# A change to a kernel

A Trainium2 kernel in raw Bass. Each change is traced through the code before it is run; then its result is given, and at the end why.

## The inputs

From the reference program:

~~~python
kernel_name = 'mk_conv_attn_hybrid_d2_conv_nhwc384_r4_77bb5d'
~~~

The reference program's inputs, by name, type and shape:

~~~text
x: float32 [8, 32, 32, 96]
L0_conv_Wg: float32 [96, 8]
L0_conv_bg: float32 [8]
L0_conv_W1: float32 [8, 96, 384]
L0_conv_b1: float32 [8, 384]
L0_conv_W2: float32 [8, 384, 96]
L0_conv_b2: float32 [8, 96]
L1_attn_w_attn: float32 [288, 96]
L1_attn_b_attn: float32 [288]
L1_attn_w_proj: float32 [96, 96]
L1_attn_b_proj: float32 [96]
L1_ffn_gate_w: float32 [96, 4]
L1_ffn_gate_b: float32 [4]
L1_ffn_w1: float32 [4, 96, 384]
L1_ffn_b1: float32 [4, 384]
L1_ffn_w2: float32 [4, 384, 96]
L1_ffn_b2: float32 [4, 96]
~~~

## The kernel

This version passes the check below. Parts that the changes do not touch are left out, as marked.

~~~python
from collections import namedtuple
from contextlib import ExitStack
import concourse.bass as bass
from concourse import mybir
F32 = mybir.dt.float32
F16 = mybir.dt.float16
BF16 = mybir.dt.bfloat16
I32 = mybir.dt.int32
U32 = mybir.dt.uint32
ALU = mybir.AluOpType
ACT = mybir.ActivationFunctionType
AX = mybir.AxisListType.X
P = 128
NIMG, T, D = 8, 1024, 96
TT = T // P
CH = 512
NC = T // CH
TC = CH // P
HID = 384
HT = HID // P
EA, EC = 8, 4
NE = EA + EC
H, HD = 6, 16
TR = 3
ONE = D
WS = 64.0
MS = 256.0
MROW = 96
NEG = -1.0e30
GA, GC = NC * EA, NC * EC
MAXU = H * (TC + 2 * TC)
W1_PARTS = NE // 2
STEPS = 2 * (TC + 2 * TC)
SU = STEPS * TR
FIRST_LOOP = 3
HB = 3
ZEROS = 8
SLOTS_A, SLOTS_C = TC * GA, TC * (GC + 1)
class Count:
    def __init__(self):
        self.k = 0
    def value(self, times=1, plus=0):
        return self.k * times + plus
class Image:
    def __init__(self, it, off):
        self.it, self.off = it, off
    def value(self, per, k):
        return self.it * per + (self.off * per + k)
def wait(eng, sem, value):
# ... lines 50 to 64 stand in the diff
CHORES = {
    "x_load":       (1, 0),
    "x_turn":       (1, 1),
    "gn_stats":     (1, 0),
    "gn_mean":      (1, 1),
    "gn_spread":    (1, 1),
    "gn_apply":     (1, 0),
    "logits_a":     (1, 1),
    "exp_a":        (1, 0),
# ... lines 74 to 76 left out
    "ln1":          (0, 0),
    "ln1_apply":    (0, 0),
    "x1_turn":      (0, 1),
    "qk":           (0, 1),
    "val":          (-1, 1),
    "keep_x1":      (-1, 0),
    "max":          (-1, 0),
    "maxima":       (-1, 1),
    "sum_inverse":  (-2, 0),
    "normalise_y":  (-2, 0),
    "project":      (-2, 1),
    "ln2":          (-2, 0),
    "ln2_apply":    (-2, 0),
    "x2_turn":      (-2, 1),
    "logits_c":     (-2, 1),
    "exp_c":        (-2, 0),
    "route_c":      (-2, 0),
    "gates_c":      (-2, 1),
    "bias_c":       (-2, 1),
    "store":        (-2, 0),
# ... lines 97 to 103 left out
def placed(*items):
    at = {}
    for slot, chore, unit, *off in items:
        at.setdefault(slot, []).append((chore, unit, off[0] if off else CHORES[chore][0]))
    return at
def maxima_at(first, last, n0, n1):
    return [(slot, "max", n0 + k) for slot, ks in spread(n1 - n0, range(first, last + 1)).items() for k in ks]
VALUES = [(0, "val", 0), (2, "val", 1)]
TO_X2 = [(4, "sum_inverse", 0), (16, "normalise_y", 0), (17, "normalise_y", 1), (19, "project", 0),
         (21, "project", 1), (22, "ln2", 0), (23, "ln2", 1)]
KEEP = [(22, "keep_x1", 0)]
# ... lines 115 to 122 stand in the diff
FRONT = [(1, "x1_turn", 0), (3, "x1_turn", 1), (5, "qk", 0), (7, "qk", 1), (12, "qk", 2), (14, "qk", 3)]
SOFT = placed((0, "exp_a", 0), (0, "route_a", 0), (1, "route_a", 1), (2, "route_a", 2), (4, "store", 0),
              (10, "gates_a", 0), (20, "bias_a", 0), (22, "bias_a", 1), *FRONT)
MAX_A = 56
def schedule(it):
    if isinstance(it, int) and it == 0:
        first = [(0, "split_w2", 0), (1, "route_a", 0, 0), (1, "route_a", 1, 0), (1, "route_a", 2, 0),
                 (2, "split_w1", 1), (3, "gates_a", 0, 0), (4, "bias_a", 0, 0), (5, "bias_a", 1, 0),
                 (6, "split_w2", 1), (7, "x_load", 0)]
        first += [(8 + 2 * n, ("split_w1", "split_w2")[n % 2], 2 + n // 2) for n in range(2 * W1_PARTS - 4)]
        first += [(25 + n, "turn_watt", n) for n in range(3)] + [(29 + n, "turn_wp", n) for n in range(2)]
        first += [(32 + 2 * n, "zero", n) for n in range(ZEROS)]
        return placed(*first, *GN), placed((0, "gn_apply", 0)), placed()
    if isinstance(it, int) and it == 1:
        first = [(0, "logits_a", 0, 0), (0, "exp_a", 0, 0), (1, "route_a", 0, 0), (1, "route_a", 1, 0),
                 (2, "route_a", 2, 0), (4, "gates_a", 0, 0), (5, "bias_a", 0, 0), (6, "bias_a", 1, 0),
                 (7, "ln1", 0, -1), (8, "ln1", 1, -1), (8, "x_load", 0), (11, "ln1_apply", 0, -1),
                 (12, "ln1_apply", 1, -1)]
        first += [(14 + 2 * n, "x1_turn", n, -1) for n in range(NC)] + [(18 + 2 * n, "qk", n, -1) for n in range(2 * NC)]
# ... lines 142 to 167 stand in the diff
                   *maxima_at(3, SLOTS_A - 1, 0, MAX_A)),
            placed(*beside_c, *maxima_at(7, 24, MAX_A, MAXU), (26, "maxima", 0)), SOFT)
PROLOGUE = ["split_gate", "x_turn", "x_turn", "gn_stats", "gn_mean", "gn_spread", "split_w1", "gn_apply", "logits_a",
            "exp_a"]
def chores(it, phase, slot):
# ... lines 173 to 188 stand in the diff
        before = m.k
        chore(name, unit, b)
        m.k = before + CHORES[name][1]
def prologue(m, chore):
    for n, name in enumerate(PROLOGUE):
        run_chores(m, chore, [(name, n - 1 if name == "x_turn" else 0, Image(0, 0))])
MAX_UNITS = [(h, i, part) for h in range(H) for i in range(TT) for part in range(1 if i < TC else 2)]
SOFT_STEPS = [(t, c, j) for t in range(2) for c in range(NC) for j in range(TC * (c + 1))]
DIAGONAL = [n for n, (t, c, j) in enumerate(SOFT_STEPS) if j >= TC * c]
def build(nc, x, cWg, cbg, cW1, cb1, cW2, cb2, w_attn, b_attn, w_proj, b_proj,
          fWg, fbg, fW1, fb1, fW2, fb2, out):
    nc.disable_value_cache = True
    with ExitStack() as ctx:
# ... lines 202 to 222 left out
        group = sb("group", [D, D])
# ... lines 224 to 228 left out
        gst = sb("gst", [D, NC, 6])
# ... lines 230 to 235 left out
        xah = sb("xah", [ONE + 1, T], F16)
        xal = sb("xal", [ONE + 1, T], F16)
        acc = sb("acc", [P, TT, D])
# ... lines 239 to 242 left out
        class Routing:
            def __init__(self, n):
# ... lines 245 to 250 left out
                self.first = sb(f"first{n}", [P, TT, 8])
                self.second = sb(f"second{n}", [P, TT, 8])
# ... lines 253 to 281 left out
        xch = sb("xch", [ONE + 1, T], F16)
        xcl = sb("xcl", [ONE + 1, T], F16)
# ... lines 284 to 287 left out
        qs = sb("qs", [MROW + 2, H, T], F16)
        ks = sb("ks", [MROW + 2, H, T], F16)
        vaug = sb("vaug", [P, TT, H, 32])
        probs = sb("probs", [P, 3, TR, CH])
        qk_dram = nc.dram_tensor("qk_dram", (2, 2, D, T), F16, kind="Internal").ap()
        rsum_dram = nc.dram_tensor("rsum_dram", (H, T), F32, kind="Internal").ap()
        ps_u = [ctx.enter_context(nc.psum_tensor(f"ps_u{i}", [P, CH], F32)) for i in range(2)]
        ps_y = [ctx.enter_context(nc.psum_tensor(f"ps_y{i}", [P, CH], F32)) for i in range(2)]
# ... lines 296 to 303 stand in the diff
        wg_loaded, b2a_loaded, b2c_loaded = sem("wg_loaded"), sem("b2a_loaded"), sem("b2c_loaded")
        watt_loaded, wproj_loaded = sem("watt_loaded"), sem("wproj_loaded")
        w1_loaded = [sem(f"w1_loaded{i}") for i in range(W1_PARTS)]
        w2_loaded = [sem(f"w2_loaded{i}") for i in range(W1_PARTS)]
        zeroed = sem("zeroed")
        zeroed_late = sem("zeroed_late")
        consts = sem("consts")
        ident_ready = sem("ident_ready")
# ... lines 312 to 315 left out
        m_full, m_free = sem("m_full"), sem("m_free")
        up_full, h_ready = sem("up_full"), sem("h_ready")
        hl_ready = sem("hl_ready")
        y_full, y_free = sem("y_full"), sem("y_free")
        mx_full, mx_free = sem("mx_full"), sem("mx_free")
        s_full, p_ready = sem("s_full"), sem("p_ready")
        causal = sem("causal")
        pv_step = sem("pv_step")
        pv_free = sem("pv_free")
# ... lines 325 to 333 left out
        sub_c, exp_c, gates_c, gt_c = sem("sub_c"), sem("exp_c"), sem("gates_c"), sem("gt_c")
# ... lines 335 to 342 left out
        x2_ready, x1r_ready = sem("x2_ready"), sem("x1r_ready")
        xo_ready, out_done = sem("xo_ready"), sem("out_done")
        QK_DMAS = 2 * 3
        half = SU // 2
# ... lines 347 to 350 left out
        def _(sp):
            sp.dma_start(wg_raw[0:D, 0:EA], cWg).then_inc(wg_loaded, 16)
            sp.dma_start(wg_raw[D:D + 1, 0:EA], cbg.rearrange("(a e) -> a e", a=1)).then_inc(wg_loaded, 16)
            sp.dma_start(wg_raw[0:D, EA:NE], fWg).then_inc(wg_loaded, 16)
            sp.dma_start(wg_raw[D:D + 1, EA:NE], fbg.rearrange("(a e) -> a e", a=1)).then_inc(wg_loaded, 16)
            raw = w1_raw[:].rearrange("d (e f) -> d e f", e=NE)
            def load_w1(part):
                e = 2 * part
                w, b, e0 = (cW1, cb1, e) if e < EA else (fW1, fb1, e - EA)
# ... lines 360 to 363 left out
            def load_w2(part):
                e = 2 * part
                w, e0 = (cW2, e) if e < EA else (fW2, e - EA)
# ... lines 367 to 372 left out
            for t in range(TT):
                sp.dma_start(b2a[8 * t:8 * t + EA, t, :], cb2).then_inc(b2a_loaded, 16)
# ... lines 375 to 384 left out
            for t in range(TT):
                sp.dma_start(b2c[8 * t:8 * t + EC, t, :], fb2).then_inc(b2c_loaded, 16)
            sp.wait_ge(zeroed_late, 1)
            def keep_qk(s, b):
                wait(sp, qk_split, b.value(2, s + 1))
                for n, part in enumerate((qk_h, qk_l)):
                    sp.dma_start(qk_dram[n, s], part[:, s, :]).then_inc(qk_out, 16)
            def stack_qk(t, b):
                wait(sp, s_full, b.value(SU, (t - 1) * half))
                wait(sp, qk_out, b.value(64, 64))
                heads = slice(TR * t, TR * (t + 1))
                for s, (dst, parts) in enumerate(((qs, (0, 1, 0)), (ks, (0, 0, 1)))):
                    for n, part in enumerate(parts):
# ... lines 398 to 400 left out
            def stack_maxima(b):
                wait(sp, m_split, b.value(1, 1))
                for n, part in enumerate((mth, mtl)):
                    sp.dma_start(qs[MROW + n:MROW + n + 1, :, :].rearrange("a h (i q) -> a (h i) q", q=P),
                                 part[:]).then_inc(m_stacked, 16)
            def spread_sums(b):
                wait(sp, yt_ready, b.value(1, 1))
# ... lines 408 to 412 left out
                wait(sp, rsum_ready, b.value(1, 1))
                sp.dma_start(rsum_dram.rearrange("h (i q) -> (h i) q", q=P), rsum[:]).then_inc(rsum_out, 16)
                wait(sp, rsum_out, b.value(16, 16))
                for g in range(TR):
                    sp.dma_start(rb[32 * g:32 * g + 32, :, :], rsum_dram.rearrange("(t g) q -> g t q", g=TR)[g:g + 1]
                                 .partition_broadcast(32)).then_inc(rb_in, 16)
            def chore(name, k, b):
                if name == "qk" and k % NC == NC - 1:
                    keep_qk(k // NC, b)
                    if k // NC == 1:
                        for t in range(2):
# ... lines 424 to 431 stand in the diff
                for n in range(STEPS + 1):
                    for name, k, b in chores(it, 2, n):
                        chore(name, k, b)
                if attend:
                    spread_sums(Image(it, -1))
            walk(iteration)
        @block.gpsimd
        def _(pool):
# ... lines 440 to 445 left out
            g.memset(group[:], 1.0 / 3.0)
# ... lines 447 to 454 left out
            for tile, value in ((xah, 1.0), (xal, 0.0), (xbh, 1.0), (xbl, 0.0), (xch, 1.0), (xcl, 0.0)):
                g.memset(tile[ONE:ONE + 1, :], value)
            pool.drain()
            grouped = group[:].rearrange("p (a r) -> p a r", r=3)
# ... lines 459 to 469 left out
            def clear_future(n, b):
                pool.wait_ge(p_ready, b.value(SU, (n + 1) * TR))
# ... lines 472 to 485 left out
                g.tensor_tensor(dst, dst, power[:], ALU.pow)
                pool.drain()
                g.tensor_tensor(shift, shift, dst, ALU.mult).then_inc(done, 1)
            def chore(name, k, b):
                if name == "gn_spread":
                    rstd(grstd[:], gvar[:], gn_var, gn_rstd, b)
                if name == "ln1" and k == 1:
                    rstd_shift(rstd1[:], shift1[:], mv1, ln1_var, ln1_rstd, b)
# ... lines 494 to 501 stand in the diff
                            pool.wait_ge(h_ready, grp.value(HT, j + 1))
                            g.tensor_tensor(hidl[:, grp.k % HB, j, :], hid[:, j, :], hidh[:, grp.k % HB, j, :],
                                            ALU.subtract).then_inc(hl_ready, 1)
                        for name, k, b in chores(it, phase, slot):
                            chore(name, k, b)
                    if up:
                        grp.k += 1
                for n in range(STEPS + 1):
                    if attend and n in DIAGONAL:
                        clear_future(n, Image(it, -1))
                    for name, k, b in chores(it, 2, n):
                        chore(name, k, b)
            for name in PROLOGUE:
                chore(name, 0, Image(0, 0))
            walk(iteration)
        @block.tensor
        def _(pe):
# ... lines 519 to 521 left out
            def split(dst, wh, wl, xh, xl, moving_x):
                pairs = ((wh, xh), (wl, xh), (wh, xl))
                for n, (w, v) in enumerate(pairs):
                    a, b = (w, v) if moving_x else (v, w)
                    last = mm(dst, a, b, n == 0, n == 2)
                return last
            def shared():
                wait(pe, m_free, m.value())
                m.k += 1
            def turn(src, c):
                shared()
                for i in range(TC):
                    last = nc.tensor.transpose(ps_m[0:D, P * i:P * (i + 1)], src[:, TC * c + i, :], ident[:])
                last.then_inc(m_full, 1)
            def logits(xh, xl, e0, n):
                shared()
                for t in range(TT):
                    tok = slice(P * t, P * (t + 1))
                    last = split(ps_m[:, 8 * t:8 * t + n], wgh[:, e0:e0 + n], wgl[:, e0:e0 + n],
                                 xh[:, tok], xl[:, tok], False)
                last.then_inc(m_full, 1)
# ... lines 543 to 545 left out
                nc.tensor.transpose(ps_m[:, 0:P], r.gates[:].rearrange("p t e -> p (t e)"), ident[:]
                                    ).then_inc(m_full, 1)
            def bias2(r, b2, ready, b, c):
                pe.wait_ge(ready, b.value(1, 1))
                shared()
                mm(ps_m[:, 0:TC * D], r.gt[:],
                   b2[:, TC * c:TC * (c + 1), :].rearrange("p t d -> p (t d)")).then_inc(m_full, 1)
            def group_mean(part, b):
                pe.wait_ge(gn_in, b.value(2, part))
# ... lines 555 to 561 stand in the diff
                tok = slice(CH * c, CH * (c + 1))
                bank = ps_u[(HT * grp.k + j) % 2]
                split(bank[:], w1h[:, w], w1l[:, w], xh[:, tok], xl[:, tok], True).then_inc(up_full, 1)
            def second_layer(group, n, i):
                e = EA * group.moe + group.e
                out = ps_y[n % 2][:, D * i:D * (i + 1)]
                tok = slice(P * i, P * (i + 1))
                if i == 0:
                    pe.wait_ge(h_ready, HT * (n + 1))
                    wait(pe, y_free, n - 1)
                for j in range(HT):
                    for part in range(2):
                        mm(out, hidh[:, n % HB, j, tok], w2s[:, e * HT + j, part, :], j == 0 and part == 0, False)
                if i == 0:
                    pe.wait_ge(hl_ready, HT * (n + 1))
                for j in range(HT):
# ... lines 578 to 590 stand in the diff
                        pe.wait_ge(w1_ready, W1_PARTS)
                        pe.wait_ge(w2_ready, W1_PARTS)
                        pe.wait_ge(b2c_loaded, 16 * TT)
                        pe.wait_ge(consts, 1)
                        pe.wait_ge(watt_ready, 1)
                        pe.wait_ge(zeroed_late, 1)
                    for slot in slots:
                        j = slot % TC
                        if up and j < HT:
                            first_layer(it, up, j)
                        if older and j < 2:
                            second_layer(older, grp.k - 2, 2 + j)
                        if down and j >= 2:
# ... lines 604 to 611 stand in the diff
                            for i in (j - 2,) if up or j == 2 else (1, 2, 3):
                                second_layer(down, grp.k - 1, i)
                        run_chores(m, chore, chores(it, phase, slot))
                    older = down if up else None
                    if up:
                        grp.k += 1
            def qk(s, c, b):
                pe.wait_ge(xb_ready, b.value(NC, NC))
                w = slice(D * s, D * (s + 1))
# ... lines 621 to 623 left out
            def values(c):
                w = slice(2 * D, 3 * D)
                shared()
                for i in range(TC):
                    tok = slice(P * (TC * c + i), P * (TC * c + i + 1))
                    last = split(ps_m[:, D * i:D * (i + 1)], wqh[:, w], wql[:, w], xbh[:, tok], xbl[:, tok], False)
                last.then_inc(m_full, 1)
            def maximum(b, k):
                h, i, part = MAX_UNITS[k]
                if k == 0:
                    pe.wait_ge(qk_stacked[0], b.value(16 * QK_DMAS, 16 * QK_DMAS))
                    wait(pe, p_ready, b.value(SU, 0))
                if k == MAXU // 2:
                    pe.wait_ge(qk_stacked[1], b.value(16 * QK_DMAS, 16 * QK_DMAS))
                wait(pe, mx_free, b.value(MAXU, k - 2))
# ... lines 639 to 642 left out
                last = mm(bank[:, 0:w], qs[0:MROW, h, P * i:P * (i + 1)], ks[0:MROW, h, k0:k0 + w],
                          True, not diagonal)
                if diagonal:
                    last = mm(bank[:, w - P:w], identb[:], mask_q[:], False, True)
                last.then_inc(mx_full, 1)
# ... lines 648 to 651 left out
            def soft_scores(b, n):
# ... lines 653 to 655 left out
                for g in range(TR):
                    k = n * TR + g
                    if n == 0 and g == 0:
                        pe.wait_ge(m_stacked, b.value(32, 32))
                        pe.wait_ge(mx_free, b.value(MAXU, MAXU))
                    if k == len(ps_r):
                        pe.wait_ge(h_ready, grp.value(HT, 0))
                    if k >= len(soft_banks):
                        pe.wait_ge(p_ready, b.value(SU, k - len(soft_banks) + 1))
# ... lines 665 to 667 left out
            def soft_values(b, n):
# ... lines 669 to 674 left out
                else:
                    pe.wait_ge(p_ready, b.value(SU, (n + 1) * TR))
                if n == 0:
                    pe.wait_ge(v_ready, b.value(NC, NC))
                if j == 0:
                    wait(pe, pv_free, b.value(4, 2 * t + c - 1))
                for g in range(TR):
                    last = mm(ps_y[(2 * t + c) % 2][32 * g:32 * g + 32, off:off + w],
                              vaug[:, j, t * TR + g, :], probs[:, n % 3, g, 0:w],
                              j == 0, j == TC * (c + 1) - 1)
                last.then_inc(pv_step, 1)
            def softmax(it, b, attend, early):
                for n in range(STEPS + 2):
                    if n < STEPS and attend and not (early and n == 0):
                        soft_scores(b, n)
                    if n == 2 and attend:
                        wait(pe, y_free, grp.value())
                    if n > 1 and attend:
                        soft_values(b, n - 2)
                    run_chores(m, chore, chores(it, 2, n))
            def project(c):
                shared()
                for i in range(TC):
                    q = P * (TC * c + i)
                    for t in range(2):
                        last = mm(ps_m[:, D * i:D * (i + 1)], yt[:, t, q:q + P], wp[:, t, :], t == 0, t == 1)
                last.then_inc(m_full, 1)
            def chore(name, k, b):
# ... lines 703 to 706 left out
                if name in ("gn_mean", "gn_spread"):
                    if name == "gn_mean" and isinstance(b.value(1, 0), int) and b.value(1, 0) == 0:
                        pe.wait_ge(zeroed, 1)
                    group_mean(1 if name == "gn_mean" else 2, b)
                if name == "logits_a":
                    if isinstance(b.value(1, 0), int) and b.value(1, 0) == 0:
                        pe.wait_ge(wg_ready, 1)
                    pe.wait_ge(xt_free, b.value(1, 1))
                    logits(xah, xal, 0, EA)
# ... lines 716 to 719 left out
                if name == "x1_turn":
                    pe.wait_ge(xn1_ready, b.value(NC, k + 1))
                    turn(xn1, k)
                if name == "qk":
                    qk(k // NC, k % NC, b)
                if name == "val":
# ... lines 726 to 728 left out
                if name == "maxima":
                    maxima_turn(b)
                if name == "project":
                    pe.wait_ge(yn_ready, b.value(2, 2))
                    project(k)
                if name == "x2_turn":
                    pe.wait_ge(xn2_ready, b.value(NC, k + 1))
                    turn(xn2, k)
                if name == "logits_c":
                    pe.wait_ge(xc_ready, b.value(NC, NC))
                    logits(*operand_c(b), EA, EC)
                if name == "gates_c":
                    gates_turn(rc_, gates_c, b)
                if name == "bias_c":
                    bias2(rc_, b2c, gt_c, b, k)
                if name == "turn_watt":
                    if k == 0:
                        pe.wait_ge(watt_loaded, 32)
                    shared()
                    nc.tensor.transpose(ps_m[0:D, 0:D], watt[:, k, :], ident[0:D, 0:D]).then_inc(m_full, 1)
                if name == "turn_wp":
                    if k == 0:
                        pe.wait_ge(wproj_loaded, 48)
# ... lines 752 to 762 stand in the diff
            pe.wait_ge(b2a_loaded, 16 * TT)
            walk(iteration)
        @block.scalar
# ... lines 766 to 773 stand in the diff
                            act.wait_ge(up_full, grp.value(HT, j + 1))
                            if j == 0:
                                wait(act, y_full, grp.value(1, 1 - HB))
                            wait(act, hl_ready, grp.value(HT, j + 1 - HT))
                            bank = ps_u[(HT * grp.k + j) % 2]
                            a.activation(hid[:, j, :], bank[:], ACT.Gelu, scale=1.0 / WS)
                            a.activation(hidh[:, grp.k % HB, j, :], bank[:], ACT.Gelu, scale=1.0 / WS
                                         ).then_inc(h_ready, 1)
                        run_chores(m, chore, chores(it, phase, slot))
                    if up:
                        grp.k += 1
# ... lines 785 to 787 left out
            def ln_apply(dst, src, rstd, shift, got, ready, b, half):
                if half == 0:
                    act.wait_ge(got, b.value(1, 1))
                for t in range(TC * half, TC * (half + 1)):
                    last = a.activation(dst[:, t, :], src[:, t, :], ACT.Identity, bias=shift[:, t:t + 1],
                                        scale=rstd[:, t:t + 1])
                last.then_inc(ready, 1)
            def x_load(b):
                wait(act, acc_ready, b.value(1, 0))
                act.dma_start(xin[:], x_d[b.value(1, 0)]).then_inc(x_loaded, 16)
            def store(b):
                act.wait_ge(xo_ready, b.value(1, 1))
                act.dma_start(out_d[b.value(1, 0)], xo[:]).then_inc(out_done, 16)
            def softmax(it, b, attend):
                for n in range(STEPS + 1):
                    if attend and n < STEPS:
                        t, c, j = SOFT_STEPS[n]
                        w = CH * (c + 1) - max(CH * c, P * j)
                        if n < 3:
                            wait(act, pv_step, b.value(STEPS, 0))
                        else:
                            act.wait_ge(pv_step, b.value(STEPS, n - 2))
                        for g in range(TR):
                            k = n * TR + g
                            act.wait_ge(s_full, b.value(SU, k + 1))
                            a.activation(probs[:, n % 3, g, 0:w], soft_bank(k)[:, 0:w], ACT.Exp,
                                         scale=float(HD) ** -0.5).then_inc(p_ready, 1)
                    run_chores(m, chore, chores(it, 2, n))
            def chore(name, k, b):
                if name == "x_load":
                    x_load(b)
                if name == "x_turn":
                    if k == 0:
                        wait(act, xt_free, b.value(1, 0))
# ... lines 822 to 824 left out
                if name in ("x1_turn", "x2_turn", "qk"):
                    c = k % NC
                    high, unscale = {"x1_turn": (xbh[0:D, :], 1.0), "x2_turn": (operand_c(b)[0][0:D, :], 1.0),
                                     "qk": (qk_h[:, k // NC, :], 1.0 / WS)}[name]
                    if name == "x1_turn" and k == 0:
                        wait(act, v_ready, b.value(NC, 0))
                    if name == "qk" and k == 0:
                        wait(act, qk_out, b.value(64, 0))
# ... lines 833 to 836 left out
                if name == "ln1_apply":
                    ln_apply(xn1, x1, rstd1, shift1, ln1_rstd, xn1_ready, b, k)
                if name == "ln2_apply":
                    ln_apply(xn2, x2, rstd2, shift2, ln2_rstd, xn2_ready, b, k)
                if name == "exp_a":
                    exponentials(ra, sub_a, exp_a, EA, b)
                if name == "exp_c":
                    exponentials(rc_, sub_c, exp_c, EC, b)
                if name == "val":
                    if k == 0:
                        wait(act, pv_step, b.value(STEPS, 0))
                        if isinstance(b.value(1, 0), int) and b.value(1, 0) == 0:
# ... lines 849 to 851 left out
                    a.activation(vaug[:, TC * k:TC * (k + 1), :, 0:HD],
                                 ps_m[:, 0:TC * D].rearrange("p (t h d) -> p t h d", t=TC, h=H),
                                 ACT.Copy, scale=1.0 / WS)
                    act.drain().then_inc(m_free, 1)
                    act.nop().then_inc(v_ready, 1)
                if name == "keep_x1":
                    wait(act, x2_ready, b.value(1, 0))
                    act.wait_ge(ln1_var, b.value(1, 1))
# ... lines 860 to 867 stand in the diff
            walk(iteration)
            act.wait_ge(out_done, 16 * NIMG)
        @block.vector
        def _(dve):
            m, grp = Count(), Count()
            his = Count()
            v = nc.vector
            def split(hi, lo, src, scale):
# ... lines 876 to 888 left out
            def split_turned(xh, xl, c, ready):
                tok = slice(CH * c, CH * (c + 1))
                low_part(xl[0:D, tok], xh[0:D, tok], 1.0)
# ... lines 892 to 900 left out
            def top_two(r):
                for dst, n in ((r.first, 0), (r.second, 1)):
                    v.tensor_tensor(dst[:], expert[:], r.idx[:, :, n:n + 1].to_broadcast([P, TT, 8]), ALU.is_equal)
                dve.drain()
                v.tensor_tensor(r.first[:], r.first[:], r.second[:], ALU.add)
# ... lines 906 to 926 left out
            def combine(group, out):
                r, c, e = (ra, rc_)[group.moe], group.c, group.e
                dve.wait_ge(y_full, grp.value(1, 1))
                wait(dve, y_free, grp.value())
                for i in range(TC):
                    t = TC * c + i
                    last = v.scalar_tensor_tensor(out=out[:, t, :], in0=ps_y[grp.k % 2][:, D * i:D * (i + 1)],
                                                  scalar=r.gates[:, t, e:e + 1], in1=acc[:, t, :],
# ... lines 935 to 959 stand in the diff
                    v.bn_stats(st[:, t, :], src[:, t, :])
                dve.drain()
                for t in tiles:
                    v.bn_aggr(mv[:, t, :], st[:, t, :])
                if half == 1:
                    dve.drain().then_inc(ready, 1)
            def split_qk(s, c, b):
                if s == 0 and c == 0:
                    wait(dve, qk_out, b.value(64, 0))
                tok = slice(CH * c, CH * (c + 1))
                low_part(qk_l[:, s, tok], qk_h[:, s, tok], 1.0 / WS)
                if c == NC - 1:
                    dve.drain().then_inc(qk_split, 1)
            def maximum(b, k):
                h, i, part = MAX_UNITS[k]
                w = min(CH, P * (i + 1) - CH * part)
                if k == 0 and isinstance(b.value(1, 0), int) and b.value(1, 0) == 0:
                    dve.wait_ge(zeroed_late, 1)
                dve.wait_ge(mx_full, b.value(MAXU, k + 1))
                v.tensor_reduce(mpart[:, h, i, part:part + 1], ps_r[k % 3][:, 0:w], AX, ALU.max
                                ).then_inc(mx_free, 1)
            def maxima(b):
# ... lines 982 to 984 left out
                wait(dve, m_stacked, b.value(32, 0))
# ... lines 986 to 988 left out
            def softmax(it, b, attend):
                ends = {TC: 0, TC + 2 * TC: 1, TC + 3 * TC: 2, 2 * (TC + 2 * TC): 3}
                for n in range(STEPS + 2):
                    run_chores(m, chore, chores(it, 2, n))
                    if attend and n - 1 in ends:
                        t, c = ends[n - 1] // NC, ends[n - 1] % NC
                        dve.wait_ge(pv_step, b.value(STEPS, n - 1))
                        v.tensor_copy(yt[:, t, CH * c:CH * (c + 1)], ps_y[ends[n - 1] % 2][0:D, :]).then_inc(pv_free, 1)
                if attend:
                    dve.drain().then_inc(yt_ready, 1)
            def chore(name, k, b):
                tiles = slice(TC * k, TC * (k + 1))
# ... lines 1001 to 1036 left out
                if name == "gn_stats":
                    dve.wait_ge(m_free, m.value())
                    for c in range(NC):
# ... lines 1040 to 1054 left out
                if name == "gn_apply":
# ... lines 1056 to 1058 left out
                    v.tensor_copy(xah[0:D, :], xt[:])
                    dve.drain()
                    v.tensor_tensor(xal[0:D, :], xt[:], xah[0:D, :], ALU.subtract).then_inc(xt_free, 1)
                if name == "logits_a":
                    scores(ra, EA, sub_a)
# ... lines 1064 to 1067 left out
                if name == "route_a" and k == 2:
# ... lines 1069 to 1071 left out
                    v.tensor_tensor(ra.prob[:], ra.ex[:], ra.first[:], ALU.mult)
                    dve.drain()
                    normalise(ra, ra.gates[:, 0:TT, :], ra.prob[:], EA, 0.0, WS).then_inc(gates_a, 1)
                if name == "gates_a":
                    gates_out(ra, gt_a, b)
                if name == "bias_a":
                    shared()
                    v.tensor_tensor(acc[:, tiles, :], ps_m[:, 0:TC * D].rearrange("p (t d) -> p t d", t=TC),
                                    xin[:, tiles, :], ALU.add).then_inc(m_free, 1)
                    if k == NC - 1:
                        dve.drain().then_inc(acc_ready, 1)
                if name == "ln1":
                    dve.drain()
                    ln_stats(x1, mv1, ln1_var, k)
                if name == "x1_turn":
                    if k == 0:
                        wait(dve, v_ready, b.value(NC, 0))
                    split_turned(xbh, xbl, k, xb_ready)
                if name == "qk":
                    split_qk(k // NC, k % NC, b)
                if name == "max":
                    maximum(b, k)
                if name == "maxima":
                    maxima(b)
                if name == "sum_inverse":
                    wait(dve, rsum_out, b.value(16, 0))
                    dve.wait_ge(sums_in, b.value(16 * H, 16 * H))
                    v.reciprocal(rsum[:], sums[:]).then_inc(rsum_ready, 1)
                if name == "normalise_y":
                    dve.wait_ge(rb_in, b.value(16 * TR, 16 * TR))
                    v.tensor_tensor(yt[:, k, :], yt[:, k, :], rb[:, k, :], ALU.mult).then_inc(yn_ready, 1)
                if name == "project":
                    if k == 0:
                        dve.wait_ge(x1r_ready, b.value(1, 1))
                    shared()
                    v.tensor_tensor(x2[:, tiles, :], ps_m[:, 0:TC * D].rearrange("p (t d) -> p t d", t=TC),
                                    x1r[:, tiles, :], ALU.add).then_inc(m_free, 1)
                    if k == NC - 1:
                        dve.drain().then_inc(x2_ready, 1)
                if name == "ln2":
                    ln_stats(x2, mv2, ln2_var, k)
                if name == "x2_turn":
                    split_turned(*operand_c(b), k, xc_ready)
                if name == "logits_c":
                    scores(rc_, EC, sub_c)
                if name == "route_c" and k == 0:
                    dve.wait_ge(exp_c, b.value(1, 1))
                    normalise(rc_, rc_.prob[:, :, 0:EC], rc_.ex[:, :, 0:EC], EC, 0.0, 1.0)
                    dve.drain()
                if name == "route_c" and k == 1:
                    largest(rc_, rc_.prob)
                if name == "route_c" and k == 2:
                    largest_at(rc_, rc_.prob)
                if name == "route_c" and k == 3:
                    top_two(rc_)
                    dve.drain()
                    v.tensor_tensor(rc_.ex[:, :, 0:EC], rc_.prob[:, :, 0:EC], rc_.first[:, :, 0:EC], ALU.mult)
                    dve.drain()
                    normalise(rc_, rc_.gates[:, 0:TT, 0:EC], rc_.ex[:, :, 0:EC], EC, 1e-9, WS).then_inc(gates_c, 1)
                if name == "gates_c":
                    gates_out(rc_, gt_c, b)
                if name == "bias_c":
                    dve.drain()
# ... lines 1135 to 1144 stand in the diff
_INS = ['x', 'L0_conv_Wg', 'L0_conv_bg', 'L0_conv_W1', 'L0_conv_b1', 'L0_conv_W2', 'L0_conv_b2',
        'L1_attn_w_attn', 'L1_attn_b_attn', 'L1_attn_w_proj', 'L1_attn_b_proj',
        'L1_ffn_gate_w', 'L1_ffn_gate_b', 'L1_ffn_w1', 'L1_ffn_b1', 'L1_ffn_w2', 'L1_ffn_b2']
def kernel(**inputs):
    import numpy as _np
    import concourse.bacc as _bacc
    from concourse import mybir as _mybir
    from concourse.bass_utils import run_bass_kernel_spmd as _run
# ... lines 1153 to 1158 left out
    args.append(nc.dram_tensor("out_dram", (NIMG, 32, 32, D), _mybir.dt.float32, kind="ExternalOutput").ap())
# ... lines 1160 to 1162 left out
~~~

## The check

Each version is built for the chip and then run in the instruction-level simulator with its race detector on. The run must end, and the outputs must be finite and agree with the reference within bounds. A version can fail by a data race, a semaphore race, a deadlock, NaN or inf, wrong values, a read of memory that it has not written, or a refusal by the build. The simulator fills memory that was never written with NaN and refuses most reads of bytes that still belong to an earlier tile.

## Change 1, to the kernel above

~~~diff
--- before.py
+++ after.py
@@ -50,15 +50,8 @@
     if not isinstance(value, int) or value > 0:
         eng.wait_ge(sem, value)
 def walk(iteration):
-    for it in range(FIRST_LOOP):
-        iteration(it, True, it >= 1, it >= 2)
-    for it in range(FIRST_LOOP, NIMG):
-        iteration(it, True, True, True)
-    iteration(NIMG, False, True, False)
-    iteration(NIMG + 1, False, False, True)
-    iteration(NIMG + 2, False, False, True)
-def image_c(it):
-    return Image(it, -3 if isinstance(it, int) and it > NIMG else -2)
+    for it in range(NIMG + 2):
+        iteration(it, 1 <= it <= NIMG)
 def spread(n, slots):
     slots = list(slots)
     return {s: range(n * i // len(slots), n * (i + 1) // len(slots)) for i, s in enumerate(slots)}
@@ -115,8 +108,6 @@
 TO_C = [(27, "ln2_apply", 0), (28, "ln2_apply", 1), (31, "x2_turn", 0), (33, "x2_turn", 1), (35, "logits_c", 0),
         (37, "exp_c", 0)]
 ROUTE_C = [(38, "route_c", 0), (40, "route_c", 1), (42, "route_c", 2), (45, "route_c", 3), (48, "gates_c", 0)]
-ROUTE_C_LATE = [(0, "route_c", 0), (0, "route_c", 1), (1, "route_c", 2), (1, "route_c", 3), (4, "gates_c", 0),
-                (5, "bias_c", 0), (6, "bias_c", 1)]
 GN = [(39, "x_turn", 0), (42, "x_turn", 1), (54, "gn_stats", 0), (56, "gn_mean", 0), (61, "gn_spread", 0)]
 GN_LATE = [(0, "gn_apply", 0), (1, "ln1", 0), (1, "ln1", 1), (2, "logits_a", 0), (4, "ln1_apply", 0),
            (4, "ln1_apply", 1)]
@@ -142,26 +133,28 @@
         return (placed(*first, (26, "val", 0), (28, "val", 1), (29, "keep_x1", 0),
                        *maxima_at(32, SLOTS_A - 1, 0, MAXU), *GN),
                 placed(*GN_LATE, (3, "maxima", 0)), SOFT)
-    if isinstance(it, int) and it == NIMG:
-        return (placed(*VALUES, (16, "sum_inverse", 0), (34, "normalise_y", 0), (35, "normalise_y", 1),
-                       (37, "project", 0), (40, "project", 1), (41, "keep_x1", 0),
-                       *maxima_at(3, SLOTS_A - 1, 0, MAXU)),
-                placed((0, "maxima", 0)),
-                placed((0, "ln2", 0), (1, "ln2", 1), (4, "ln2_apply", 0), (5, "ln2_apply", 1), (6, "x2_turn", 0),
-                       (8, "x2_turn", 1), (11, "logits_c", 0), (12, "exp_c", 0), (13, "route_c", 0),
-                       (14, "route_c", 1), (15, "route_c", 2), (16, "route_c", 3), (21, "gates_c", 0)))
-    if isinstance(it, int) and it == NIMG + 1:
+    if it == NIMG - 1:
+        return (placed(*VALUES, *TO_X2, *KEEP, *TO_C, *ROUTE_C, *maxima_at(3, SLOTS_A - 1, 0, MAXU)),
+                placed((0, "maxima", 0), (0, "ln1", 0), (0, "ln1", 1), (1, "ln1_apply", 0), (1, "ln1_apply", 1)),
+                placed(*FRONT))
+    if it == NIMG:
         return (placed(),
-                placed((1, "bias_c", 0, -3), (4, "bias_c", 1, -3), (5, "sum_inverse", 0), (14, "normalise_y", 0),
-                       (15, "normalise_y", 1), (16, "project", 0), (18, "project", 1), (19, "ln2", 0),
-                       (20, "ln2", 1), (25, "ln2_apply", 0), (26, "ln2_apply", 1), (28, "x2_turn", 0),
-                       (30, "x2_turn", 1)),
-                placed((0, "store", 0, -3)))
-    if isinstance(it, int) and it == NIMG + 2:
+                placed((0, "val", 0), (1, "bias_c", 0, -3), (3, "val", 1), (4, "sum_inverse", 0), (6, "bias_c", 1, -3),
+                       (12, "normalise_y", 0), (13, "normalise_y", 1), (14, "project", 0), (16, "project", 1),
+                       (17, "ln2", 0), (18, "ln2", 1), (19, "keep_x1", 0), (22, "ln2_apply", 0), (23, "ln2_apply", 1),
+                       (25, "x2_turn", 0), (27, "x2_turn", 1), (29, "logits_c", 0), (31, "exp_c", 0),
+                       (33, "route_c", 0), (34, "route_c", 1), (35, "route_c", 2), (38, "route_c", 3),
+                       (39, "store", 0, -3), (39, "gates_c", 0), (40, "bias_c", 0), (44, "bias_c", 1),
+                       *maxima_at(2, 43, 0, MAXU), (45, "maxima", 0)),
+                placed())
+    if it == NIMG + 1:
         return (placed(),
-                placed((0, "logits_c", 0, -3), (0, "exp_c", 0, -3),
-                       *((slot, name, unit, -3) for slot, name, unit in ROUTE_C_LATE)),
-                placed((0, "store", 0, -3)))
+                placed((3, "sum_inverse", 0), (7, "normalise_y", 0), (8, "normalise_y", 1), (9, "project", 0),
+                       (10, "project", 1), (10, "ln2", 0), (11, "ln2", 1), (12, "ln2_apply", 0), (13, "ln2_apply", 1),
+                       (14, "x2_turn", 0), (15, "x2_turn", 1), (17, "logits_c", 0), (18, "exp_c", 0),
+                       (19, "route_c", 0), (20, "route_c", 1), (21, "route_c", 2), (22, "route_c", 3),
+                       (23, "store", 0, -3), (23, "gates_c", 0), (24, "bias_c", 0), (26, "bias_c", 1)),
+                placed((0, "store", 0)))
     beside_c = [(1, "bias_c", 0), (5, "ln1", 0), (6, "bias_c", 1), (6, "ln1", 1), (10, "ln1_apply", 0),
                 (11, "ln1_apply", 1), (13, "gn_apply", 0), (18, "logits_a", 0)]
     return (placed((1, "x_load", 0), *VALUES, *TO_X2, *KEEP, *TO_C, *ROUTE_C, *GN,
@@ -173,16 +166,26 @@
     for name, unit, off in schedule(it)[phase].get(slot, ()):
         if off is None or not isinstance(it, int) or 0 <= it + off < NIMG:
             yield name, unit, Image(it, off or 0)
-Group = namedtuple("Group", "moe c e")
-def rounds(moe_a, moe_c):
-    groups = [Group(0, c, e) for c in range(NC) for e in range(EA)] * moe_a
-    groups += [Group(1, c, e) for c in range(NC) for e in range(EC)] * moe_c
-    if not moe_a:
+Group = namedtuple("Group", "moe c e b")
+def groups_of(it):
+    def dense(b, cs):
+        return [Group(1, c, e, b) for c in cs for e in range(EC)]
+    first = [Group(0, c, e, it) for c in range(NC) for e in range(EA)] if it < NIMG else []
+    if it == NIMG:
+        return first, dense(NIMG - 3, range(NC)) + dense(NIMG - 2, (0,))
+    if it == NIMG + 1:
+        return first, dense(NIMG - 2, (1,)) + dense(NIMG - 1, range(NC))
+    return first, dense(it - 2, range(NC)) if 2 <= it < NIMG - 1 else []
+def rounds(it):
+    first, second = groups_of(it)
+    groups = first + second
+    if not first:
         yield None, None, 0, range(SLOTS_A)
-    for n, (up, down) in enumerate(zip(groups + [None], [None] + groups) if groups else ()):
-        phase, g = (0, n) if moe_a and n < GA + (not moe_c) else (1, n - GA * moe_a)
-        yield up, down, phase, range(TC * g, TC * (g + 1))
-    if not moe_c:
+    for n, (up, down) in enumerate(zip(groups + [None], [None] + groups)):
+        late = second and n >= len(first)
+        g = n - len(first) if late else n
+        yield up, down, 1 if late else 0, range(TC * g, TC * (g + 1))
+    if not second:
         yield None, None, 1, range(SLOTS_C)
 def run_chores(m, chore, some):
     for name, unit, b in some:
@@ -296,8 +299,7 @@
         ps_r = [ctx.enter_context(nc.psum_tensor(f"ps_r{i}", [P, CH], F32)) for i in range(3)]
         ps_m = ctx.enter_context(nc.psum_tensor("ps_m", [P, CH], F32))
         def operand_c(b):
-            last = isinstance(b.value(1, 0), int) and b.value(1, 0) == NIMG - 1
-            return (xah, xal) if last else (xch, xcl)
+            return (xah, xal) if b.value(1, 0) == NIMG - 2 else (xch, xcl)
         soft_banks = ps_r + ps_u
         def soft_bank(k):
             return soft_banks[k % len(soft_banks)]
@@ -424,8 +426,8 @@
                             stack_qk(t, b)
                 if name == "maxima":
                     stack_maxima(b)
-            def iteration(it, moe_a, attend, moe_c):
-                for _, _, phase, slots in rounds(moe_a, moe_c):
+            def iteration(it, attend):
+                for _, _, phase, slots in rounds(it):
                     for slot in slots:
                         for name, k, b in chores(it, phase, slot):
                             chore(name, k, b)
@@ -494,8 +496,8 @@
                 if name == "ln2" and k == 1:
                     rstd_shift(rstd2[:], shift2[:], mv2, ln2_var, ln2_rstd, b)
             grp = Count()
-            def iteration(it, moe_a, attend, moe_c):
-                for up, _, phase, slots in rounds(moe_a, moe_c):
+            def iteration(it, attend):
+                for up, _, phase, slots in rounds(it):
                     for slot in slots:
                         j = slot % TC
                         if up and j < HT:
@@ -555,7 +557,7 @@
                 shared()
                 mm(ps_m[0:D, 0:1], group[:], gmv[:, 0:1] if part == 1 else gspread[:]).then_inc(m_full, 1)
             def first_layer(it, group, j):
-                xh, xl = (xah, xal) if group.moe == 0 else operand_c(image_c(it))
+                xh, xl = (xah, xal) if group.moe == 0 else operand_c(Image(group.b, 0))
                 e, c = EA * group.moe + group.e, group.c
                 wait(pe, h_ready, grp.value(HT, j - 1))
                 w = slice((e * HT + j) * P, (e * HT + j + 1) * P)
@@ -578,13 +580,13 @@
                     last = mm(out, hidl[:, n % HB, j, tok], w2s[:, e * HT + j, 0, :], False, j == HT - 1)
                 if i == TC - 1:
                     last.then_inc(y_full, 1)
-            def moes(it, moe_a, moe_c, early):
+            def moes(it, early):
                 starts = isinstance(it, int) and it == 0
                 first = True
                 older = None
-                if moe_a:
+                if it < NIMG:
                     pe.wait_ge(xt_free, Image(it, 0).value(1, 1))
-                for up, down, phase, slots in rounds(moe_a, moe_c):
+                for up, down, phase, slots in rounds(it):
                     if starts and up and up.c == 0 and up.e % 2 == 0:
                         pe.wait_ge(w1_ready, up.e // 2 + 1)
                     if starts and phase == 1:
@@ -604,8 +606,7 @@
                             if j == 2 and early and not up:
                                 soft_scores(Image(it, -1), 0)
                             if first:
-                                if not (isinstance(it, int) and it > NIMG + 1):
-                                    wait(pe, pv_free, Image(it, -2).value(4, 4))
+                                wait(pe, pv_free, Image(it, -2).value(4, 4))
                                 first = False
                             if starts and j == 2 and down.c == 0 and down.e % 2 == 0:
                                 pe.wait_ge(w2_ready, down.e // 2 + 1)
@@ -752,11 +753,10 @@
                     shared()
                     nc.tensor.transpose(ps_m[0:D, 0:D], wpad[:, k, :, :].rearrange("o g d -> o (g d)"),
                                         ident[0:D, 0:D]).then_inc(m_full, 1)
-            def iteration(it, moe_a, attend, moe_c):
-                if not (isinstance(it, int) and it > NIMG + 1):
-                    wait(pe, p_ready, Image(it, -2).value(SU, SU))
-                early = moe_a and attend and moe_c
-                moes(it, moe_a, moe_c, early)
+            def iteration(it, attend):
+                wait(pe, p_ready, Image(it, -2).value(SU, SU))
+                early = attend and len(groups_of(it)[1]) > 0
+                moes(it, early)
                 softmax(it, Image(it, -1), attend, early)
             pe.wait_ge(ident_ready, 1)
             prologue(m, chore)
@@ -766,8 +766,8 @@
         def _(act):
             m, grp = Count(), Count()
             a = nc.scalar
-            def moes(it, moe_a, moe_c):
-                for up, _, phase, slots in rounds(moe_a, moe_c):
+            def moes(it):
+                for up, _, phase, slots in rounds(it):
                     for slot in slots:
                         j = slot % TC
                         if up and j < HT:
@@ -860,8 +860,8 @@
                     a.activation(x1r[:], x1[:], ACT.Copy).then_inc(x1r_ready, 1)
                 if name == "store":
                     store(b)
-            def iteration(it, moe_a, attend, moe_c):
-                moes(it, moe_a, moe_c)
+            def iteration(it, attend):
+                moes(it)
                 softmax(it, Image(it, -1), attend)
             x_load(Image(0, 0))
             prologue(m, chore)
@@ -935,25 +935,25 @@
                                                   op0=ALU.mult, op1=ALU.add)
                 last.then_inc(y_free, 1)
                 grp.k += 1
-            def combined(it, group):
+            def combined(group):
                 last = group.e == (EA, EC)[group.moe] - 1
                 if last and group.c == 0 and group.moe == 0:
-                    wait(dve, x1r_ready, Image(it, 0).value(1, 0))
+                    wait(dve, x1r_ready, group.b)
                 if last and group.c == 0 and group.moe == 1:
-                    wait(dve, out_done, image_c(it).value(16, 0))
+                    wait(dve, out_done, 16 * group.b)
                 combine(group, (x1, xo)[group.moe] if last else acc)
-            def moes(it, moe_a, moe_c):
+                if last and group.c == NC - 1 and group.moe == 1:
+                    dve.drain().then_inc(xo_ready, 1)
+            def moes(it):
                 older = None
-                for up, down, phase, slots in rounds(moe_a, moe_c):
+                for up, down, phase, slots in rounds(it):
                     for slot in slots:
                         run_chores(m, chore, chores(it, phase, slot))
                         if older and slot % TC == 1:
-                            combined(it, older)
+                            combined(older)
                     if down and not up:
-                        combined(it, down)
+                        combined(down)
                     older = down if up else None
-                if moe_c:
-                    dve.drain().then_inc(xo_ready, 1)
             def ln_stats(src, mv, ready, half):
                 tiles = range(TC * half, TC * (half + 1))
                 for t in tiles:
@@ -1135,10 +1135,9 @@
                     shared()
                     v.tensor_tensor(acc[:, tiles, :], ps_m[:, 0:TC * D].rearrange("p (t d) -> p t d", t=TC),
                                     x2[:, tiles, :], ALU.add).then_inc(m_free, 1)
-                    if k == NC - 1:
-                        dve.drain()
-            def iteration(it, moe_a, attend, moe_c):
-                moes(it, moe_a, moe_c)
+                    dve.drain()
+            def iteration(it, attend):
+                moes(it)
                 softmax(it, Image(it, -1), attend)
             prologue(m, chore)
             walk(iteration)
~~~

### Trace

1. Hunks in order.
- `walk`: iterations 0..9 instead of 0..10; `attend` is true for 1..8; `image_c` is gone.
- `ROUTE_C_LATE` removed; the schedules for it=7, 8, 9 are rewritten.
- `Group` gains `b`. `groups_of`/`rounds`: it=8 runs 12 dense groups (image 5, then image 6 c=0); it=9 runs 12 (image 6 c=1, then image 7); it=7 runs no dense groups.
- `operand_c`: image 6, not image 7, uses `xah/xal`.
- SP, Pool, PE, ACT and DVE loops change signature; PE's `pv_free`/`p_ready` guards and `early` change.
- DVE `combined` waits on `16 * group.b` or `group.b`; `xo_ready` moves into the last c=1 combine; `bias_c` drains for both units.

2. Loop shapes. GA=16, GC=8, SLOTS_A=64, SLOTS_C=36.
it=2: 16+8 groups, 25 rounds. n=16 is late with g=0, slots 0..3 of phase 1; n=24 gives slots 32..35, as before.
it=7: `second` is empty, so n=16 stays in phase 0 (slots 64..67, no chores), then one idle phase 1 pass runs the chores.
it=8 and 9: an idle phase 0 pass, then 13 rounds, slots 0..51. The highest chore slots are 45 and 26, so nothing is dropped.
Dense images: 0..4 in it 2..6, then 5, 6, 7. Each is covered once for both c.

3. Chores per image. Image 5: x2, `logits_c`, `route_c`, `gates_c` in it=7 (offset -2); `bias_c` in it=8 with -3; `store` at slot 39 with -3.
Image 6: `val`, `max`, `maxima`, `keep_x1` in it=7; the rest in it=8; store in it=9 slot 23 (-3).
Image 7: `x1_turn` and `qk` through FRONT in it=7, `val`/`max` in it=8, x2 onward in it=9, store in phase 2 (-2).
Semaphore totals therefore still advance one image at a time.

4. Does `acc` get overwritten while an earlier image accumulates? Group n is up at slots 4n..4n+3, and DVE combines it at slot 4n+9, after that slot's chores.
it=8: image 5's group 7 combines at slot 37. Image 6's `bias_c` runs at 40 and 44. Group 8 combines at 41, after the drain now issued for k=0.
it=9: group 3 (image 6, c=1) combines at 21. `bias_c` for image 7 is at 24 and 26, and group 4 combines at 25. Unit 1's tokens are not needed until group 8, at slot 41. Closed by DVE order plus `dve.drain()`.

5. Are `rc_.gates` replaced too early? `normalise(rc_, rc_.gates...)` runs in `route_c` k=3: slot 38 in it=8, after combine 37; slot 22 in it=9, after combine 21. Each margin is one slot, both are on DVE itself, and the `dve.drain()` in `combined` stands between the combine and the overwrite. `route_c` 0..2 touch `prob`, `ex` and the indices; the combine reads only `r.gates`. `gt` for image 5 was last read by `bias2` at slot 6, before `gates_c` at 39.

6. Operands. Image 6 writes `xah/xal` at slots 25 and 27 of it=8. Their last readers are image 7's first layers in it=7. ACT and DVE write only after the turn's `m_full`, and PE matmuls complete in program order, as the Trainium skill's TensorE page states, so those reads are over. Row 96 is set for all three pairs by `g.memset(tile[ONE:ONE + 1, :], value)`. Image 6's group 8 reads from slot 32, after `logits_c` at 29 has waited `xc_ready`.

7. it=9 is tighter: image 7's group 4 starts at slot 16, while `logits_c` with the `xc_ready` wait is at slot 17, after that slot's first layer. `first_layer` itself waits only `h_ready`. Does PE read `xch` unwritten?
Groups 4..7 are c=0, so they read tokens 0..511, produced by `x2_turn` unit 0 at slot 14. Unit 1 at slot 15 begins with `shared()`: `wait(pe, m_free, m.value())`, which requires release of unit 0's `ps_m`. That release must follow both the ACT high part and the DVE low part; DVE computes `low_part(xl[0:D, tok], xh[0:D, tok], 1.0)` from ACT's result. The body of `low_part` is left out, so the exact instruction carrying `m_free` is not visible. A release on the subtract covers both halves, since the chain runs ACT, DVE, PE. Unit 1's tokens are first read by `logits_c` at slot 17, after its `xc_ready` wait, and by group 8 from slot 32. No failure appears in the printed lines.

8. `xo`. Image 5 c=0 last: slot 21 of it=8, `wait(dve, out_done, 80)`; image 4 was stored in it=6. Group 7 at slot 37 raises `xo_ready` to 6, and ACT's store at 39 waits 6. Group 11 (image 6 c=0 last) combines at the end of it=8 and waits 96, image 5's store.
it=9: group 3 raises 7 at slot 21, store at 23 waits 7; group 7 at slot 37 waits 112; the final combine raises 8. The final `out_done` of 128 is reached.

9. x2 and x1r. `bias_c` of image 5 reads x2 at slots 1 and 6, before `project` of image 6 at 14 and 16. Image 6's reads are at 40 and 44, before it=9's project at 9 and 10. `project` k=1 drains before `ln2` in the same slot 10.
`keep_x1` for image 7 at slot 19 waits `x2_ready` 7, given at slot 16. In it=7, group 7's A combine waits `x1r_ready` 7, supplied by KEEP at slot 22, before slot 37.

10. Attention in it=8. `val` k=0 waits `pv_step` 168, all of image 6. 72 maxima fit in slots 2..43 and `maxima` is at 45. `early` is true, so PE calls `soft_scores` at slot 50 and waits for `m_stacked` 256 and `mx_free` 576.
Could that cycle? DVE's slot 45 chore needs only PE's slot 45 transpose, `m_stacked` 224 (image 6's, already waited for by PE in it=7) and earlier combines (group 8 at slot 41). SP must first leave `spread_sums` of image 6, which needs `rsum_ready` from DVE slot 4, and `normalise_y` at 12 consumes its result. Nothing waits backwards. k=0..2 use `ps_r` alone; `ps_u` waits for `h_ready`.
In it=7 `early` is false, and the ordinary softmax starts after `maxima` in phase 1.

11. Other PE guards. it=8: `pv_free` value 28 and p_ready 7*SU, both finished by it=7's softmax. it=9: 32 and 8*SU, finished by it=8. it=0 and 1: values not positive or already waited as before.
In it=9 nobody attends, and SP's `spread_sums` for image 7 waits `rsum_ready` from slot 3, with `rb` used at 7. Pool's `ln2` at 11 precedes ACT's `ln2_apply` at 12.

12. `y_free`/`y_full` counting uses `grp.k` everywhere. Group n's second layer starts at slot 4n+6 and needs n-1 combines; group n-2 is combined at 4n+1. Every DVE round still combines each group once, including the final `if down and not up`.

13. Weighing: each reused tile is retired at least one slot ahead, by a drain on its own engine or through a named semaphore. The riskiest access is image 7's first layer at slot 16 of it=9, closed by `wait(pe, m_free, m.value())` at slot 15. The remaining doubt is the omitted `low_part`. The forecast is a pass.

Verdict before the run: it passes the check (chance of passing: 86 in 100).

### Result

The version passed the check.

## Why change 1 passed

A near version failed with a data race:

~~~text
RaceCondition: Single-core race (core 0)
READ(acc) without proper synchronization with prior op WRITE(acc) which is DVE instruction #2262, but this READ is only synchronized with DVE instructions through #2261.
Prior Instruction I-25098 : DVE TensorTensor wait:S[m_full]>=195 out=[dt.float32@acc_set:[[768, 128], [1, 384]]] in=[dt.float32@ps_m_set:[[512, 128], [1, 384]], dt.float32@x2_set:[[768, 128], [1, 384]]] op=AluOpType.add  update:S[m_free]++1
[cut]
~~~

From that version to this one:

~~~diff
--- before.py
+++ after.py
@@ -1136,6 +1136,5 @@
                     v.tensor_tensor(acc[:, tiles, :], ps_m[:, 0:TC * D].rearrange("p (t d) -> p t d", t=TC),
                                     x2[:, tiles, :], ALU.add).then_inc(m_free, 1)
-                    if k == NC - 1:
-                        dve.drain()
+                    dve.drain()
             def iteration(it, attend):
                 moes(it)
~~~

The weak place is `acc` between the two `bias_c` units. In it=8, image 6's unit 0 writes tiles 0..3 at slot 40, group 8 combines those tiles at slot 41 (`in1=acc[:, t, :]`), and unit 1 comes only at slot 44. In it=9 the order repeats at slots 24, 25 and 26. The now unconditional `dve.drain()` stands between write and read.

The near version drained only at `k == NC - 1`, after that read. Its message names the pair's first half: DVE TensorTensor I-25098, `acc` from its start, 384 columns, `m_full>=195`, read while synchronized only through #2261. Its output is unit 0. Taking 25 `m_full` increments per image plus 5 for the weight turns (some `CHORES` lines are left out), 195 is image 6's unit 0; the reader is therefore likely group 8's combine.

The starting kernel had the same conditional drain. There unit 0 and unit 1 ran at slots 1 and 6 of phase 1 (1 and 4, then 5 and 6, in the last two iterations), and the first dense combine came at slot 9, so unit 1's drain covered both.

The deciding rule is the message's: a read of `acc` needs synchronization with the earlier DVE write. The Trainium skill's VectorE page agrees that the automatic pipeline flush does not make a same-engine read-after-write safe, but adds that one intervening DVE op removed the staleness. In it=8 `max` chores run on DVE between that write and that read; in it=9 no chore does. Neither case was run on a chip.

The trace in hindsight. The forecast was right. Step 4 decided it: it put `bias_c` at slots 40 and 44, group 8's combine at 41, and credited "the drain now issued for k=0", then found the same at 24, 25 and 26 in it=9. Recounts agree: 4n+9 gives 37 and 41 for groups 7 and 8, 24 times 7 is 168, 8 times 72 is 576, and 16 times 7 is 112. Step 13 ranked the `xch` read at slot 16 as riskiest, whereas the near run broke on `acc`. Step 7 rested on the left-out body of `low_part`; the pass shows that the checker found no race there and settles nothing about the chip.

To carry over. When a schedule change moves a consumer between two units of one producer on VectorE, check that a drain or wait follows each unit, not just the last one.
